# A change to a kernel

A Trainium2 kernel in raw Bass. Each change is traced through the code before it is run; then its result is given, and at the end why.

## The inputs

From the reference program:

~~~python
kernel_name = 'mk_seq_postln_d2_jaxref_r4_7f2bab'
~~~

The reference program's inputs, by name, type and shape:

~~~text
L0_attn_x: float32 [4, 1024, 256]
L0_attn_w_qkv: float32 [768, 256]
L0_attn_w_out: float32 [256, 256]
L0_ffn_W_r: float32 [256, 256]
L0_ffn_W_k: float32 [256, 256]
L0_ffn_W_v: float32 [256, 256]
L0_ffn_mu_r: float32 [256]
L0_ffn_mu_k: float32 [256]
L1_attn_Wq: float32 [256, 256]
L1_attn_bq: float32 [256]
L1_attn_Wk: float32 [256, 256]
L1_attn_bk: float32 [256]
L1_attn_Wv: float32 [256, 256]
L1_attn_bv: float32 [256]
L1_attn_Wo: float32 [256, 256]
L1_attn_bo: float32 [256]
L1_attn_random_features: float32 [16, 64]
L1_ffn_ln1_g: float32 [256]
L1_ffn_ln1_b: float32 [256]
L1_ffn_Wqkv: float32 [256, 768]
L1_ffn_Wproj: float32 [256, 256]
L1_ffn_ln2_g: float32 [256]
L1_ffn_ln2_b: float32 [256]
L1_ffn_Wgate: float32 [256, 8]
L1_ffn_W1: float32 [8, 256, 1024]
L1_ffn_b1: float32 [8, 1024]
L1_ffn_W2: float32 [8, 1024, 256]
L1_ffn_b2: float32 [8, 256]
~~~

## The kernel

This version passes the check below. Parts that the changes do not touch are left out, as marked.

~~~python
from collections import namedtuple
from contextlib import ExitStack
import numpy as np
import concourse.bass as bass
from concourse import mybir
ALU = mybir.AluOpType
ACT = mybir.ActivationFunctionType
AX = mybir.AxisListType
F32 = mybir.dt.float32
BF16 = mybir.dt.bfloat16
U32 = mybir.dt.uint32
P = 128
B, T, D = 4, 1024, 256
NT = T // P
NC = D // P
H, HD = 16, 16
HG = 4
# ... lines 18 to 20 left out
SCALE = HD ** -0.5
# ... lines 22 to 24 left out
RING = 3
RING_COLUMNS = 1536
WQ = P + WINDOW
E_, F_, TOPK = 8, 1024, 2
N = B * T
CAP = 2 * N // E_
NF = F_ // P
CT = CAP // P
# ... lines 33 to 35 left out
BANK = 512
# ... lines 37 to 39 left out
def semaphores(nc, ctx, prefix, names):
    made = {n: ctx.enter_context(nc.semaphore(f"{prefix}_{n}")) for n in names.split()}
    return named(dict(made, all=[h for n, h in made.items() if not n.endswith("_gathered")]))
def dve_chain(dve, sem):
    count = [0]
    def link(ins):
        count[0] += 1
        ins.then_inc(sem, 1)
        dve.wait_ge(sem, count[0])
    return link
# ... lines 50 to 87 left out
        self.bank, self.after, used = {}, {}, {}
# ... lines 89 to 145 left out
class Plan(Planner):
# ... lines 147 to 200 left out
        self.batches, self.batch_of, self.column, self.freed_by = {}, {}, {}, {}
# ... lines 202 to 217 left out
    def describe(self):
        groups, windowed, add = self.groups, self.windowed, self.add
# ... lines 220 to 234 left out
        def prep(j):
            b = self.batch[2 * j]
            rows = (("refill", 1, NC - 1, b) if b else None) if windowed[2 * j] else ("h_take", 1, NC - 1, b)
# ... lines 238 to 259 left out
        def load(g, y=None):
            last = ("power",) + self.last_piece(g - RING, 1) if g >= RING else None
# ... lines 262 to 266 left out
        def unit(g, h):
# ... lines 268 to 278 left out
            last = name("reduce", g, 4 * h + 3, self.pieces(g, *self.key_spans(g, 4 * h + 3)[-1])[-1])
            if h and not windowed[g]:
                add(("least", g, h), "DVE", 0.1, last)
                last = ("least", g, h)
# ... lines 283 to 339 left out
        add = self.add
# ... lines 341 to 452 left out
    def wait_bank(self, pe, x, s):
        y = self.after[x]
        if y is not None and y[0] not in LAYER_KINDS:
            x = self.left_by(y)
            pe.wait_ge({"proj": s.pj_read, "fetch": s.fetched, "max": s.max_read, "rows": s.rows_read, "turn": s.rest_done, "values": s.o_read, "exp": s.exp_done,
# ... lines 458 to 460 left out
    def done(self, eng, s, *x):
        eng.wait_ge(s._asdict()[SIGNAL.get(x[0], x[0])], self.order[x] + 1)
SLOTS_OF = (((0, 1, 2), (3, 4), (5,)), ((0, 3, 5), (1, 4), (2,)))
def attend_and_pass_on(nc, u, s, x_dram, later, early_in, slots_gathered, slots_dram, z_dram, x4_dram):
# ... lines 465 to 496 left out
    def bank_of(*x):
        return u.psum[:, plan.bank[x], :]
    def bank_pair(*x):
        return bank_of(*x).rearrange("p (t d) -> p t d", t=2)
    def half(h):
        return slice(BANK * h, BANK * h + BANK)
    def four(h):
# ... lines 504 to 526 left out
    sem = s._asdict()
    xa = u.xa[:, :, 1:T + 1]
    with nc.Block() as block:
        @block.sync
        def _(sp):
            for x in plan.program["SP"]:
# ... lines 533 to 537 left out
                elif kind == "load":
                    _, g, a, slot, y = x
# ... lines 540 to 547 left out
                elif kind == "spread":
                    _, g, h = x
# ... lines 550 to 578 left out
            for out in s.x3_out, s.x4_out, s.z_out:
                sp.wait_ge(out, 16 * B)
        @block.tensor
        def _(pe):
            for x in plan.program["PE"]:
# ... lines 584 to 694 left out
                elif kind == "fetch":
                    _, y, c, b = x
# ... lines 697 to 710 left out
                elif kind == "max":
# ... lines 712 to 714 left out
                    last = e == P * t + P
# ... lines 716 to 754 left out
                elif kind == "out":
# ... lines 756 to 760 left out
                    ins.then_inc(s.out_ready, 1)
# ... lines 762 to 768 left out
        def _(act):
            link = dve_chain(act, s.act_link)
            def take(b, x, turn, out, gain=None, offset=None):
                _, h, c = x
# ... lines 773 to 776 left out
            for x in plan.program["ACT"]:
                kind = x[0]
                if kind in LAYER_KINDS:
# ... lines 780 to 809 left out
                    elif kind.endswith("_act"):
# ... lines 811 to 816 left out
                        ins = act.activation(places[out][1][:, t, :], places[out][0][:, t, :], ACT.Identity,
                                             scale=w.rstd[:, n, t:t + 1], bias=w.shift[:, n, t:t + 1])
# ... lines 819 to 840 left out
                    elif kind == "q_exp":
                        _, h, c = x
# ... lines 843 to 855 left out
                if kind == "power":
# ... lines 857 to 860 left out
                    if freed and heads[0] == 0:
                        act.wait_ge(s.pv_done, order[("values",) + freed] + 1)
                    act.activation(probs_of((g, h2, t), a, e)[:, heads[0]:heads[-1] + 1, :], bank, ACT.Exp,
                                   scale=SCALE).then_inc(s.exp_done, 1)
# ... lines 865 to 882 left out
                elif kind == "lines":
# ... lines 884 to 886 left out
                    act.activation(u.mrow[n % 2][0:3 * HG, :], rows_bank(("rows",) + x[1:])[0:3 * HG, :], ACT.Copy).then_inc(s.rows_read, 1)
                elif kind == "collect":
                    h2 = x[2]
                    act.wait_ge(s.pv_done, order[plan.final_values(g, h2)] + 1)
                    if g:
                        act.wait_ge(s.out_ready, order[("out", g - 1, h2)] + 1)
# ... lines 893 to 903 left out
                elif kind == "refill":
                    _, y, c, b = x
# ... lines 906 to 911 left out
        def _(dve):
# ... lines 913 to 920 left out
            for x in plan.program["DVE"]:
                kind = x[0]
                if kind in LAYER_KINDS:
# ... lines 924 to 949 left out
                    elif kind.endswith("_scale"):
                        name, h = norm_step(x)
                        w, n = u.norms[norm_of[name]], both(name)
                        root, nt, rstd = (y[:, 0:n, four(h)] for y in (w.root, w.nt, w.rstd))
# ... lines 954 to 1004 left out
                    elif kind == "k1_sum":
# ... lines 1006 to 1009 left out
                        ins = dve.tensor_tensor(u.kfeat[:, half(k)].rearrange("p (t d) -> p t d", t=2), bank_pair("k1", k, b),
                                                u.bk[:, :].unsqueeze(1).broadcast_to([P, 2, D]), ALU.add)
                    elif kind == "k_feat":
                        k = x[1]
                        done(dve, b, "k1_exp", k)
                        ins = dve.scalar_tensor_tensor(u.kfeat[:, half(k)], bank_of("k1", k, b), 1.0, u.kfeat[:, half(k)],
                                                       ALU.min, ALU.max)
                    elif kind == "v1_sum":
                        k = x[1]
                        done(dve, b, "v1", k)
                        ins = dve.tensor_tensor(u.o[:, 2 * k:2 * k + 2, :], bank_pair("v1", k, b),
                                                u.bv[:, :].unsqueeze(1).broadcast_to([P, 2, D]), ALU.add)
                    elif kind == "q_feat":
                        _, h, c = x
                        done(dve, b, "q_low", h, c)
                        ins = dve.scalar_tensor_tensor(xa[:, c, half(h)], bank_of("q1", h, c, b), u.bq_plus[:, c:c + 1],
                                                       xa[:, c, half(h)], ALU.add, ALU.max)
                    elif kind == "kv_mask":
                        done(dve, b, "kv")
                        ins = dve.tensor_tensor(u.kvm[:, :, :], bank_of("kv", b)[:, 0:D].rearrange("p (c x) -> p c x", c=NC),
                                                u.blocks[:, :].unsqueeze(1).broadcast_to([P, NC, P]), ALU.mult)
                    elif kind == "top":
                        done(dve, b, "logits")
                        chained(dve.tensor_copy(u.lg[:, :, :].rearrange("p t e -> p (t e)"), bank_of("logits", b)[:, 0:NT * E_]))
# ... lines 1034 to 1036 left out
                        ins = dve.tensor_tensor(u.gexp[:, :, :], u.lg[:, :, :], u.top[:, :, 0:1].broadcast_to([P, NT, E_]),
                                                ALU.subtract)
                    elif kind == "index":
# ... lines 1040 to 1043 left out
                        for k in range(TOPK):
                            ins = dve.tensor_tensor(u.is_it[:, k, :, :], u.iota[:, :].unsqueeze(1).broadcast_to([P, NT, E_]),
                                                    u.expert[:, k, :].unsqueeze(2).broadcast_to([P, NT, E_]), ALU.is_equal)
                        chained(ins)
                        ins = dve.tensor_tensor(u.chosen[:, :, :], u.is_it[:, 0, :, :], u.is_it[:, 1, :, :], ALU.add)
                    elif kind == "gates":
# ... lines 1050 to 1052 left out
                        for k in range(TOPK):
                            ins = dve.tensor_tensor(u.pick[:, k, :, :], u.is_it[:, k, :, :], u.gexp[:, :, :], ALU.mult)
                        chained(ins)
                        chained(dve.tensor_reduce(u.gate[:, :, :], u.pick[:, :, :, :], AX.X, ALU.add))
                        ins = dve.tensor_tensor(u.gate[:, :, :], u.gate[:, :, :],
                                                u.gsum[:, :].unsqueeze(1).broadcast_to([P, TOPK, NT]), ALU.mult)
                    elif kind == "place":
                        done(dve, b, "position")
                        done(dve, b, "gates")
                        pos = bank_of("position", b)[:, 0:NT * E_].rearrange("p (t e) -> p t e", e=E_)
                        for k in range(TOPK):
                            ins = dve.tensor_tensor(u.pick[:, k, :, :], u.is_it[:, k, :, :], pos, ALU.mult)
# ... lines 1065 to 1068 left out
                        chained(dve.scalar_tensor_tensor(u.place[:, :, :], u.expert[:, :, :], float(CAP), u.place[:, :, :],
                                                      ALU.mult, ALU.add))
                        chained(dve.tensor_scalar(u.keep[:, :, :], u.keep[:, :, :], -DROPPED, DROPPED, ALU.mult, ALU.add))
                        if b:
                            dve.wait_ge(slots_gathered, 16 * TOPK * NT * b)
# ... lines 1074 to 1082 left out
                    continue
                g = x[1]
                n = order[x]
                if kind == "rotate":
                    t = x[2]
                    r = u.psum[:, plan.bank[("proj", g, t)], :]
# ... lines 1089 to 1091 left out
                    dve.tensor_tensor(u.product[n % 2][:, :, :, :],
                                      r[:, 0:256].rearrange("p (a y) -> p a y", a=4).unsqueeze(1).broadcast_to([P, 2, 4, 64]),
                                      u.cossin[:, :, t, :].unsqueeze(2).broadcast_to([P, 2, 4, 64]), ALU.mult
                                      ).then_inc(s.product_done, 1)
                elif kind == "rest":
# ... lines 1097 to 1099 left out
                    dve.tensor_tensor(u.rest[n % 2][:, :, :], turned_bank(g, x[2]), split_of(x[2], 0), ALU.subtract
                                      ).then_inc(s.rest_done, 1)
                elif kind == "reduce":
                    t, (heads, a, e) = x[2:]
                    dve.wait_ge(s.max_ready, n + 1)
                    some = slice(heads[0], heads[-1] + 1)
# ... lines 1106 to 1114 left out
                elif kind == "divide":
                    h2 = x[2]
                    dve.wait_ge(s.out_ready, n + 1)
# ... lines 1118 to 1129 left out
                    r = u.psum[:, plan.bank[("out",) + x[1:]], :].rearrange("p (t h x) -> p t h x", t=4, h=HG)
                    chained(dve.reciprocal(u.rden[:, :, :], r[:, :, :, HD]))
                    k = HG * HD * plan.place_of(g)
                    dve.tensor_tensor(
                        o_of(g)[:, 4 * h2:4 * h2 + 4, k:k + HG * HD].rearrange("p t (h d) -> p t h d", h=HG),
                        r[:, :, :, 0:HD], u.rden[:, :, :].unsqueeze(3).broadcast_to([P, 4, HG, HD]),
                        ALU.mult).then_inc(s.out_read, 1)
        @block.gpsimd
        def _(pool):
            link = dve_chain(pool, s.chain)
            def parts_of_maxima(n, g, h):
# ... lines 1141 to 1147 left out
                parts = u.mparts[n % 2][:, 0:4 * 3 * HG].rearrange("p (t x) -> p t x", t=4)
                part = [parts[:, :, HG * i:HG * i + HG].rearrange("p t h -> p h t") for i in range(3)]
                rest = u.mrest[:, :].rearrange("p (h t) -> p h t", t=4)
                link(pool.tensor_copy(part[0], m))
                link(pool.tensor_tensor(rest, m, part[0], ALU.subtract))
                link(pool.tensor_copy(part[1], rest))
                pool.tensor_tensor(part[2], rest, part[1], ALU.subtract).then_inc(s.m_parts, 1)
                pool.wait_ge(s.m_parts, n + 1)
            none = pool.to_reg(0.0)
            for x in plan.program["POOL"]:
                kind = x[0]
                if kind in LAYER_KINDS:
                    x, b = x[:-1], x[-1]
                    if kind == "scatter":
                        _, k, t = x
                        done(pool, b, "place")
                        pool.indirect_dma_start(
                            out=slots_dram, out_offset=bass.IndirectOffsetOnAxis(ap=u.write_at[:, k, t:t + 1], axis=0),
                            in_=u.entry[:, k, t, :], in_offset=None, bounds_check=E_ * CAP - 1, oob_is_err=False
                        ).then_inc(slots_gathered, 16)
                        continue
# ... lines 1169 to 1171 left out
                    elif kind == "square":
                        _, h, c = x
                        done(pool, b, "relu", h, c)
                        ins = pool.tensor_tensor(u.xk[:, c, :], u.xk[:, c, :], u.xk[:, c, :],
                                                 ALU.mult)
# ... lines 1177 to 1180 left out
                    elif kind == "residual":
                        h = x[1]
                        done(pool, b, "x2_turn", h, 1)
                        ins = pool.tensor_tensor(u.src[:, four(h), :], u.src[:, four(h), :],
                                                 u.bo[:, :].unsqueeze(1).broadcast_to([P, 4, D]), ALU.add)
                    elif kind == "q_low":
                        _, h, c = x
                        done(pool, b, "q_exp", h, c)
                        ins = pool.tensor_scalar(xa[:, c, half(h)], xa[:, c, half(h)], 1.0, None, ALU.min)
                    ins.then_inc(sem[SIGNAL.get(kind, kind)], 1)
                    continue
                n = order[x]
                if x[0] == "clear":
                    _, g, h2, t = x
# ... lines 1195 to 1197 left out
                    for n, (y, z, ahead) in enumerate(edges):
                        block = probs_of(x[1:], a, e, y, z)
                        ins = pool.affine_select(out=block, in_=block, pattern=[[0, HG], [1 if ahead else -1, z - y]],
# ... lines 1201 to 1203 left out
                        if n + 1 < len(edges):
                            link(ins)
                    ins.then_inc(s.cleared, 1)
                elif x[0] == "parts":
# ... lines 1208 to 1219 left out
                elif x[0] == "low":
                    pool.wait_ge(s.mid_done, n + 1)
                    pool.tensor_tensor(split_of(x[2], 2), u.rest[n % 2][:, :, :], split_of(x[2], 1), ALU.subtract
                                       ).then_inc(s.low_done, 1)
ORDER = tuple([(0, True)] * NG + [x for b in range(B - 1) for x in [(b + 1, True)] * NG + [(b, False)] * NG] +
              [(B - 1, False)] * NG)
ROUND_SEMS = (LAYER_SEMS + " back_ready pj_ready pj_read product_done added turned high_done rest_done mid_done low_done "
            "src_in turned_back fetched back_read rows_ready rows_read max_ready max_read least_done m_parts m_rows0 m_rows1 "
            "exp_ready exp_done cleared pv_done o_read out_ready out_read chain " + " ".join(f"load{n}_in" for n in range(RING + 2)))
def constants():
# ... lines 1230 to 1237 left out
    return {
# ... lines 1239 to 1244 left out
        "c_iota": np.repeat(np.arange(E_, dtype=np.float32)[None], P, 0),
        "c_next_token": (P * np.arange(NT)[None] + p).astype(np.uint32),
        "c_empty": np.repeat(np.stack([N + np.arange(P), 0 * np.arange(P)], 1).reshape(1, 2 * P), E_ * CT, 0).astype(np.uint32),
        "c_spare_rows": np.zeros((P, D), np.float32),
# ... lines 1249 to 1251 left out
def attention_buffers(nc, ctx, u):
# ... lines 1253 to 1256 left out
    sbuf(nc, ctx, u, "src", [P, NT, D])
    sbuf(nc, ctx, u, "xt", [P, NC, T])
    sbuf(nc, ctx, u, "xa", [P, NC, T + 1])
    sbuf(nc, ctx, u, "o", [P, NT, D])
# ... lines 1261 to 1268 left out
    for name, shape, dtype, n in (("product", [P, 2, 4, HG * HD], F32, 2), ("rot", [P, 2, P], F32, 2), ("mparts", [P, 3 * 3 * HG + P], BF16, 2),
                                  ("mrow", [3 * HG, BANK], BF16, 2),
# ... lines 1271 to 1275 left out
def turn_tiles(pe, src, u, s, chunks=range(NC), half_ready=None):
    for h in range(2):
        if half_ready is not None:
            pe.wait_ge(half_ready, h + 1)
        for c in chunks:
            for t in range(4):
                ins = pe.transpose(u.psum[:, 2 * c + h, P * t:P * t + P], src[:, 4 * h + t, P * c:P * c + P], u.id32[:, :])
            ins.then_inc(s.turned, 1)
def take_turned(act, dst, u, s, before, gain=None, offset=None, chunks=range(NC)):
    for h in range(2):
        for n, c in enumerate(chunks):
            act.wait_ge(s.turned, before + len(chunks) * h + n + 1)
            d = dst[:, c, BANK * h:BANK * h + BANK]
            if gain is None:
                act.activation(d, u.psum[:, 2 * c + h, :], ACT.Copy).then_inc(s.taken, 1)
            else:
                act.activation(d, u.psum[:, 2 * c + h, :], ACT.Identity, scale=gain[:, c:c + 1],
                               bias=offset[:, c:c + 1]).then_inc(s.taken, 1)
def pair(x, k):
    return x[:, 2 * k:2 * k + 2, :].rearrange("p t d -> p (t d)")
def scatter_slots(pool, u, slots_dram, gathered):
    for k in range(TOPK):
        for t in range(NT):
            pool.indirect_dma_start(
                out=slots_dram, out_offset=bass.IndirectOffsetOnAxis(ap=u.write_at[:, k, t:t + 1], axis=0),
                in_=u.entry[:, k, t, :], in_offset=None, bounds_check=E_ * CAP - 1, oob_is_err=False
            ).then_inc(gathered, 16)
MOE_SEMS = ("consts_in w0_in w1_in rows_in floats entries_turned entries_taken x0_gathered x1_gathered turned taken "
            "h_ready h_done y_ready y_added y_done summed")
def load_expert(sp, e, u, s, w1_dram, w2_dram):
    sem = (s.w0_in, s.w1_in)[e % 2]
    sp.dma_start(u.w1[e % 2][:, :, :], w1_dram[e:e + 1, :, :].rearrange("o (c p) f -> p (o c) f", p=P)).then_inc(sem, 16)
    sp.dma_start(u.w2[e % 2][:, :, :], w2_dram[e:e + 1, :, :].rearrange("o (n p) d -> p (o n) d", p=P)).then_inc(sem, 16)
def gather_tokens(pool, e, u, s, z_dram):
    for t in range(CT):
        pool.indirect_dma_start(
# ... lines 1312 to 1320 stand in the diff
            sp.dma_start(u.b1[:, :], b1_dram).then_inc(s.consts_in, 16)
            sp.dma_start(u.b2b[:, :, :].rearrange("p e d -> p (e d)"),
                         b2_dram.rearrange("e d -> (e d)").unsqueeze(0).partition_broadcast(P)
                         .rearrange("p o d -> p (o d)")).then_inc(s.consts_in, 16)
            load_expert(sp, 0, u, s, w1_dram, w2_dram)
            sp.wait_ge(slots_gathered, 16 * TOPK * NT * B)
            sp.dma_start(u.slot_rows[:, :, :], slots_dram.rearrange("(r p) o -> r p o", p=P)).then_inc(s.rows_in, 16)
            load_expert(sp, 1, u, s, w1_dram, w2_dram)
# ... lines 1329 to 1355 stand in the diff
                pe.wait_ge(gathered[e % 2], 16 * CT * (e // 2 + 1))
                for h in range(2):
                    for c in range(NC):
                        for t in range(4):
                            ins = pe.transpose(u.psum[:, 4 + 2 * c + h, P * t:P * t + P],
                                               u.xg[e % 2][:, 4 * h + t, P * c:P * c + P], u.id32[:, :])
                        ins.then_inc(s.turned, 1)
            pe.wait_ge(s.floats, 2)
            for x in range(2):
# ... lines 1365 to 1395 stand in the diff
                for h in range(2):
                    for c in range(NC):
                        act.wait_ge(s.turned, 4 * e + 2 * h + c + 1)
                        act.activation(u.xgt[:, c, BANK * h:BANK * h + BANK], u.psum[:, 4 + 2 * c + h, :], ACT.Identity,
                                       scale=u.ln2g[:, c:c + 1], bias=u.ln2b[:, c:c + 1]).then_inc(s.taken, 1)
            act.wait_ge(s.consts_in, 32)
            take(0)
# ... lines 1403 to 1416 stand in the diff
            dve.tensor_copy(u.slot_floats[:, 0, :], u.slot_rows[:, :, 0]).then_inc(s.floats, 1)
            dve.tensor_copy(u.slot_floats[:, 1, :], u.slot_rows[:, :, 1].bitcast(F32)).then_inc(s.floats, 1)
            dve.wait_ge(s.entries_turned, 1)
            dve.tensor_copy(u.ids[:, :], u.psum[:, 0, 0:E_ * CT]).then_inc(s.entries_taken, 1)
            dve.wait_ge(s.entries_turned, 2)
# ... lines 1422 to 1480 stand in the diff
                link(ins)
                for i in range(4 * h, 4 * h + 4):
# ... lines 1483 to 1508 stand in the diff
            ("entry", [P, TOPK, NT, 2], U32), ("write_at", [P, TOPK, NT], U32), ("gate", [P, TOPK, NT], F32),
            ("ln2g", [P, NC], F32), ("ln2b", [P, NC], F32)):
        sbuf(nc, ctx, u, name, shape, dtype)
    u["psum"] = ctx.enter_context(nc.psum_tensor("b_psum", [P, 8, BANK], F32))
def layer_buffers(nc, ctx, u):
    for name in "wout wr wk0 wv0 wq1 wk1 wv1 wo1 wproj".split():
        sbuf(nc, ctx, u, name, [P, NC, D])
    sbuf(nc, ctx, u, "wqkv0", [P, NC, NG, 192])
    sbuf(nc, ctx, u, "wqkv1", [P, NC, NG, 192])
    sbuf(nc, ctx, u, "wgate", [P, NC, E_])
    for name in "mur muk bq bq_plus ln1g ln1b".split():
        sbuf(nc, ctx, u, name, [P, NC])
    sbuf(nc, ctx, u, "one", [P, 1])
    sbuf(nc, ctx, u, "minus", [P, 1])
    for name in "bk bv bo".split():
        sbuf(nc, ctx, u, name, [P, D])
    sbuf(nc, ctx, u, "rft", [64, P])
    sbuf(nc, ctx, u, "blocks", [P, P])
    sbuf(nc, ctx, u, "bg", [P, P])
    for name, shape, dtype in (
            ("topi", [P, NT, 8], U32),
            ("expert", [P, TOPK, NT], F32),
            ("place", [P, TOPK, NT], F32), ("keep", [P, TOPK, NT], F32),
            ("gsum", [P, NT], F32), ("count", [P, E_], F32), ("chosen", [P, NT, E_], BF16), ("before", [P, E_], BF16),
            ("next_token", [P, NT], U32), ("iota", [P, E_], F32), ("upto", [P, P], BF16), ("ones16", [P, P], BF16)):
        sbuf(nc, ctx, u, name, shape, dtype)
    sbuf(nc, ctx, u, "early", [P, NT * D])
    u["xtr"] = u["early"][:, :].rearrange("p (c t) -> p c t", c=NC)
    u["kfeat"] = u["early"][:, :]
    u["dx"], u["xk"] = (u["early"][:, NC * BANK * i:NC * BANK * (i + 1)].rearrange("p (c t) -> p c t", c=NC) for i in range(2))
    u["x3"] = u["early"][:, :].rearrange("p (t d) -> p t d", d=D)
    sbuf(nc, ctx, u, "am", [P, NC, D])
    sbuf(nc, ctx, u, "kvm_mt", [P, 2, NC, P])
    u["kvm"], u["mt"] = u["kvm_mt"][:, 0, :, :], u["kvm_mt"][:, 1, :, :]
    def parts(whole):
        at = [0]
        def some(*shape):
# ... lines 1546 to 1548 left out
            assert at[0] <= NC * D
            names = "abc"[:len(shape)]
            return x.rearrange(f"p ({' '.join(names)}) -> p {' '.join(names)}", **dict(zip(names[1:], shape[1:])))
        return some
    def norm_rows(some):
        return named({"bn": some(NT, 6), "mv": some(NT, 2), **{n: some(2, NT) for n in "var lnv root nt rstd shift".split()}})
    some = parts(u["am"][:, :, :].rearrange("p c x -> p (c x)"))
    u["lg"], u["top"], u["gexp"] = some(NT, E_), some(NT, 8), some(NT, E_)
    u["is_it"] = some(TOPK * NT, E_).rearrange("p (k t) e -> p k t e", k=TOPK)
    some = parts(u["kvm_mt"][:, :, :, :].rearrange("p a c x -> p (a c x)"))
    u["pick"] = some(TOPK * NT, E_).rearrange("p (k t) e -> p k t e", k=TOPK)
    routing = norm_rows(some)
    sbuf(nc, ctx, u, "stats", [P, NT * 8 + 12 * NT])
    u["norms"] = [norm_rows(parts(u["stats"][:, :])), routing]
LATER_WEIGHTS = "wout wr wk0 wv0 wq1 wk1 wv1 wo1 wproj wqkv1".split()
def set_up(nc, ctx, made, a, slots_dram, z_dram, x4_dram, later, early_in):
    u = named(made)
    loaded = ctx.enter_context(nc.semaphore("weights_in"))
    s = semaphores(nc, ctx, "first", "turned taken")
# ... lines 1568 to 1574 left out
    with nc.Block() as block:
        @block.sync
        def _(sp):
            sp.dma_start(u.src[:, :, :], a["x"][0:1, :, :].rearrange("o (t p) d -> p (o t) d", p=P)).then_inc(loaded, 16)
            for n in names:
                sp.dma_start(made[n][:], a[n]).then_inc(loaded, 16)
            sp.dma_start(tables, a["tables"]).then_inc(loaded, 16)
            for n in ("bk", "bv", "bo"):
                sp.dma_start(made[n][:, :], a[n].partition_broadcast(P).rearrange("p o d -> p (o d)")).then_inc(loaded, 16)
            for j in range(P // HD):
                sp.dma_start(u.rft[:, HD * j:HD * j + HD], a["rft"]).then_inc(loaded, 16)
            sp.dma_start(slots_dram.rearrange("(r p) o -> r (p o)", p=P), a["empty"]).then_inc(loaded, 16)
            for dram in (z_dram, x4_dram):
                sp.dma_start(dram[N:N + P, :], a["spare_rows"]).then_inc(loaded, 16)
            sp.dma_start(u.y[:, :, :], a["x"][EARLY:EARLY + 1, :, :].rearrange("o (t p) d -> p (o t) d", p=P)).then_inc(early_in, 16)
            sp.wait_ge(loaded, 16 * (count + 3))
            for n in LATER_WEIGHTS:
                sp.dma_start(made[n][:], a[n]).then_inc(later, 16)
        @block.vector
        def _(dve):
            dve.memset(u.v[:, :, :, :], 1.0)
            dve.memset(u.before[:, :], 0.0)
            dve.memset(u.one[:, :], 1.0)
            dve.memset(u.xa[:, :, 0:1], 0.0)
            dve.memset(u.minus[:, :], -1.0)
            for i in range(2):
                dve.memset(u.mparts[i][:, :], 0.0)
            dve.memset(u.ones16[:, :], 1.0)
            dve.wait_ge(loaded, 16 * (count + 3))
            for i, t in enumerate(bf16_tables):
                part = tables[:, sum(width[:i]):sum(width[:i + 1])]
                dve.tensor_copy(t, part if width[i] == P else part.rearrange("p (h w) -> p h w", h=2))
            dve.tensor_scalar(u.bk[:, :], u.bk[:, :], 1.0, None, ALU.add)
            dve.tensor_scalar(u.bq_plus[:, :], u.bq[:, :], 1.0, None, ALU.add).then_inc(fixed, 1)
            dve.wait_ge(gram, 1)
            dve.tensor_tensor(u.bg[:, :], u.psum[:, 4, 0:P], u.blocks[:, :], ALU.mult).then_inc(fixed, 1)
        @block.gpsimd
        def _(pool):
            for i in range(RING):
                pool.memset(u.qk[i][KS:KS + 32, HG:2 * HG, :], 1.0)
        @block.tensor
        def _(pe):
            pe.wait_ge(loaded, 16 * (count + 3))
            pe.matmul(u.psum[:, 4, 0:P], u.rft[:, :], u.rft[:, :], start=True, stop=True).then_inc(gram, 1)
            turn_tiles(pe, u.src, u, s)
        @block.scalar
        def _(act):
            take_turned(act, u.xa[:, :, 1:T + 1], u, s, 0)
def two_layers(nc, a, out):
    slots_dram = nc.dram_tensor("slots", (E_ * CAP, 2), U32, kind="Internal").ap()
    z_dram = nc.dram_tensor("normed", (N + P, D), F32, kind="Internal").ap()
    x4_dram = nc.dram_tensor("before_last_norm", (N + P, D), F32, kind="Internal").ap()
    with ExitStack() as ctx:
# ... lines 1628 to 1630 left out
        slots_gathered = ctx.enter_context(nc.semaphore("slots_gathered"))
        moe = semaphores(nc, ctx, "moe", MOE_SEMS)
        last = semaphores(nc, ctx, "last", LAST_SEMS)
        nc.scalar.preload_act_table_set("natural_log_exp_and_others")
        with ExitStack() as layer:
# ... lines 1636 to 1638 left out
            later = ctx.enter_context(nc.semaphore("later_weights_in"))
            early_in = ctx.enter_context(nc.semaphore("early_rows_in"))
            set_up(nc, ctx, made, a, slots_dram, z_dram, x4_dram, later, early_in)
            u = named(made)
            attend_and_pass_on(nc, u, rounds, a["x"], later, early_in, slots_gathered, slots_dram, z_dram, x4_dram)
        with ExitStack() as layer:
            made = dict(lasting)
            for i in range(2):
                sbuf(nc, layer, made, f"w1{i}", [P, NC, F_])
                sbuf(nc, layer, made, f"w2{i}", [P, NF, D])
                sbuf(nc, layer, made, f"xg{i}", [P, CT, D])
            for q in range(4):
                sbuf(nc, layer, made, f"ye{q}", [P, 2, D])
            for n, count in (("w1", 2), ("w2", 2), ("xg", 2), ("ye", 4)):
                made[n] = [made[f"{n}{i}"] for i in range(count)]
            sbuf(nc, layer, made, "b2b", [P, E_, D])
            sbuf(nc, layer, made, "xgt", [P, NC, CAP])
            sbuf(nc, layer, made, "hid", [P, NF, CAP])
            sbuf(nc, layer, made, "slot_rows", [E_ * CT, P, 2], U32)
            sbuf(nc, layer, made, "slot_floats", [E_ * CT, 2, P])
            sbuf(nc, layer, made, "ids", [P, E_ * CT], U32)
            sbuf(nc, layer, made, "slot_gates", [P, E_ * CT])
            sbuf(nc, layer, made, "b1", [P, E_ * NF])
            sbuf(nc, layer, made, "rows", [P, B * NT, D])
            sbuf(nc, layer, made, "last_bn", [P, B * NT, 6])
            sbuf(nc, layer, made, "last_mv", [P, B * NT, 2])
# ... lines 1665 to 1673 stand in the diff
    x = {k: np.asarray(v) for k, v in inputs.items()}
    def rows(w):
        return np.ascontiguousarray(w.reshape(NC, P, -1).transpose(1, 0, 2))
    def cols(v):
        return np.ascontiguousarray(v.reshape(-1, P).T)
    def grouped(w):
        return np.ascontiguousarray(w.reshape(NC, P, 3, NG, HG * HD).transpose(1, 0, 3, 2, 4).reshape(P, NC, NG, 192))
    by_head = x["L1_ffn_Wqkv"].reshape(D, H, 3, HD).transpose(0, 2, 1, 3)
    arrays = {
        "x": x["L0_attn_x"],
        "wqkv0": grouped(x["L0_attn_w_qkv"].T.reshape(D, 3, H, HD)),
        "wout": rows(x["L0_attn_w_out"].T), "wr": rows(x["L0_ffn_W_r"].T), "wk0": rows(x["L0_ffn_W_k"].T),
        "wv0": rows(x["L0_ffn_W_v"].T), "mur": cols(x["L0_ffn_mu_r"]), "muk": cols(x["L0_ffn_mu_k"]),
        "wq1": rows(x["L1_attn_Wq"]), "wk1": rows(x["L1_attn_Wk"]), "wv1": rows(x["L1_attn_Wv"]),
        "wo1": rows(x["L1_attn_Wo"]), "bq": cols(x["L1_attn_bq"]), "bk": x["L1_attn_bk"][None],
        "bv": x["L1_attn_bv"][None], "bo": x["L1_attn_bo"][None],
        "rft": np.ascontiguousarray(x["L1_attn_random_features"].T),
        "ln1g": cols(x["L1_ffn_ln1_g"]), "ln1b": cols(x["L1_ffn_ln1_b"]),
        "ln2g": cols(x["L1_ffn_ln2_g"]), "ln2b": cols(x["L1_ffn_ln2_b"]),
        "wqkv1": grouped(by_head), "wproj": rows(x["L1_ffn_Wproj"]), "wgate": rows(x["L1_ffn_Wgate"]),
        "W1": x["L1_ffn_W1"], "b1": cols(x["L1_ffn_b1"]), "W2": x["L1_ffn_W2"], "b2": x["L1_ffn_b2"],
    }
    for name, table in constants().items():
        arrays[name[2:]] = table
    nc = bacc.Bacc("TRN2", target_bir_lowering=False, num_devices=1)
    sent, a = {}, {}
    for name, v in arrays.items():
        sent["in_" + name] = np.ascontiguousarray(v)
        a[name] = nc.dram_tensor("in_" + name, v.shape, mybir.dt.from_np(v.dtype), kind="ExternalInput").ap()
    out = nc.dram_tensor("out", (B, T, D), F32, kind="ExternalOutput").ap()
    two_layers(nc, a, out)
    return run(nc, [sent], core_ids=[0]).results[0]["out"]
~~~

## The check

Each version is built for the chip and then run in the instruction-level simulator with its race detector on. The run must end, and the outputs must be finite and agree with the reference within bounds. A version can fail by a data race, a semaphore race, a deadlock, NaN or inf, wrong values, a read of memory that it has not written, or a refusal by the build. The simulator fills memory that was never written with NaN and refuses most reads of bytes that still belong to an earlier tile. The race detector takes semaphore waits and drains, with what follows from them, as order. Queue order serves between TensorE's matmuls and transposes, except in the row-tile case below; on another engine it does not order a compute instruction's write after an earlier compute instruction's read, whatever the distance. It also counts as data races, when nothing orders them, two engines on one PSUM bank and 32-partition quadrant, reads included; two matmuls from different row tiles of one tiling mode into one bank and quadrant; and two Pool instructions in which different Q7 cores both read or both write the same 16 partitions, the cores being counted from each operand's start partition. A wait on an engine's compute instruction covers its earlier compute instructions. Most reads of SBUF or PSUM bytes last written under another tensor's name are refused, padding included.

## Change 1, to the kernel above

~~~diff
--- before.py
+++ after.py
@@ -1312,9 +1312,19 @@
             out=u.xg[e % 2][:, t, :], out_offset=None, in_=z_dram,
             in_offset=bass.IndirectOffsetOnAxis(ap=u.ids[:, CT * e + t:CT * e + t + 1], axis=0),
             bounds_check=N + P - 1, oob_is_err=True).then_inc((s.x0_gathered, s.x1_gathered)[e % 2], 16)
-def experts(nc, u, s, slots_gathered, slots_dram, z_dram, w1_dram, b1_dram, w2_dram, b2_dram, x4_dram):
+LAST_SEMS = ("var_ready ln_done root_ready scale_ready act_ready dve_ready pool_ready out_done chain dve_chain "
+             + " ".join(f"x{h}_in" for h in range(2 * B)))
+HALVES = 2 * B
+def pieces_of(e):
+    return [(0, 1), (2, 3), (4, 5), (6, 7)] if e + 1 < E_ else [(0, 1), (2, 3), (4, 5), (6,), (7,)]
+def bank_of(e, t):
+    return t // 2 if e + 1 < E_ else 4 + t // 2 if t + 1 < CT else 0
+def hidden_order(e):
+    return [(n, h) for n in range(NF) for h in range(2)] if e + 1 < E_ else [(n, h) for h in range(2) for n in range(NF)]
+def experts(nc, u, s, last, slots_gathered, slots_dram, z_dram, w1_dram, b1_dram, w2_dram, b2_dram, x4_dram, out_dram):
     weights_in = (s.w0_in, s.w1_in)
     gathered = (s.x0_gathered, s.x1_gathered)
+    rows_in = [h for n, h in last._asdict().items() if n.startswith("x")]
     with nc.Block() as block:
         @block.sync
         def _(sp):
@@ -1329,27 +1339,53 @@
             for e in range(2, E_):
                 sp.wait_ge(s.y_ready, 4 * (e - 1))
                 load_expert(sp, e, u, s, w1_dram, w2_dram)
+            def rows(dram, h):
+                return dram[BANK * h:BANK * h + BANK, :].rearrange("(t p) d -> p t d", p=P)
+            sp.wait_ge(s.summed, 16 * E_ * CT)
+            for h in range(HALVES):
+                sp.dma_start(u.rows[:, 4 * h:4 * h + 4, :], rows(x4_dram, h)).then_inc(rows_in[h], 16)
+            for h in range(HALVES):
+                for applied in last.act_ready, last.dve_ready, last.pool_ready:
+                    sp.wait_ge(applied, h + 1)
+                sp.dma_start(rows(out_dram.rearrange("b t d -> (b t) d"), h), u.rows[:, 4 * h:4 * h + 4, :]
+                             ).then_inc(last.out_done, 16)
+            sp.wait_ge(last.out_done, 16 * HALVES)
         @block.gpsimd
         def _(pool):
             scatter_slots(pool, u, slots_dram, slots_gathered)
             pool.wait_ge(s.entries_taken, 2)
             gather_tokens(pool, 0, u, s, z_dram)
             gather_tokens(pool, 1, u, s, z_dram)
+            piece = 0
             for e in range(E_):
-                for q in range(4):
-                    pool.wait_ge(s.y_done, 4 * e + q + 1)
-                    for t in range(2):
-                        column = CT * e + 2 * q + t
+                for tiles in pieces_of(e):
+                    piece += 1
+                    pool.wait_ge(s.y_done, piece)
+                    for t in tiles:
+                        column = CT * e + t
                         if column:
                             pool.wait_ge(s.summed, 16 * column)
                         pool.indirect_dma_start(
                             out=x4_dram, out_offset=bass.IndirectOffsetOnAxis(ap=u.ids[:, column:column + 1], axis=0),
-                            in_=u.ye[q][:, t, :], in_offset=None, bounds_check=N + P - 1, oob_is_err=True,
+                            in_=u.ye[t // 2][:, t % 2, :], in_offset=None, bounds_check=N + P - 1, oob_is_err=True,
                             compute_op=ALU.add).then_inc(s.summed, 16)
-                    if q == 0 and e + 2 < E_:
+                    if tiles[0] == 0 and e + 2 < E_:
                         pool.wait_ge(s.turned, 4 * (e + 1))
                         gather_tokens(pool, e + 2, u, s, z_dram)
-            pool.wait_ge(s.summed, 16 * E_ * CT)
+            link = dve_chain(pool, last.chain)
+            for h in range(HALVES):
+                four = slice(4 * h, 4 * h + 4)
+                root, scales = u.last_root[:, four], u.scales[:, four]
+                pool.wait_ge(last.root_ready, h + 1)
+                link(pool.tensor_tensor(scales, root, root, ALU.mult))
+                link(pool.tensor_tensor(scales, scales, u.last_var[:, four], ALU.mult))
+                link(pool.tensor_scalar(scales, scales, -0.5, 1.5, ALU.mult, ALU.add))
+                link(pool.tensor_tensor(scales, scales, root, ALU.mult))
+                link(pool.tensor_tensor(u.shifts[:, four], u.last_mv[:, four, 0], scales, ALU.mult))
+                pool.tensor_scalar(u.shifts[:, four], u.shifts[:, four], -1.0, None, ALU.mult).then_inc(last.scale_ready, 1)
+                i = 4 * h + 2
+                pool.tensor_scalar(u.rows[:, i, :], u.rows[:, i, :], u.last_mv[:, i, 0:1], u.scales[:, i:i + 1],
+                                   ALU.subtract, ALU.mult).then_inc(last.pool_ready, 1)
         @block.tensor
         def _(pe):
             def turn(e):
@@ -1365,31 +1401,44 @@
                 pe.transpose(u.psum[:, x, 0:E_ * CT], u.slot_floats[:, x, :], u.id32[0:E_ * CT, 0:E_ * CT]
                              ).then_inc(s.entries_turned, 1)
             turn(0)
+            def hidden(e, k, n, h):
+                if n == 0:
+                    pe.wait_ge(s.taken, 4 * e + 2 * h + 2)
+                if k >= 4:
+                    pe.wait_ge(s.h_done, 16 * e + k - 3)
+                elif e:
+                    pe.wait_ge(s.y_added, 4 * (e - 1) + k + 1)
+                for c in range(NC):
+                    ins = pe.matmul(u.psum[:, k % 4, :], u.w1[e % 2][:, c, P * n:P * n + P],
+                                    u.xgt[:, c, BANK * h:BANK * h + BANK], start=(c == 0), stop=(c == NC - 1))
+                ins.then_inc(s.h_ready, 1)
+            def values(e, tiles):
+                for t in tiles:
+                    for n in range(NF):
+                        ins = pe.matmul(u.psum[:, bank_of(e, t), D * (t % 2):D * (t % 2) + D], u.hid[:, n, P * t:P * (t + 1)],
+                                        u.w2[e % 2][:, n, :], start=(n == 0), stop=(n == NF - 1))
+                ins.then_inc(s.y_ready, 1)
             for e in range(E_):
                 pe.wait_ge(weights_in[e % 2], 32 * (e // 2 + 1))
-                for n in range(NF):
-                    for h in range(2):
-                        k = 2 * n + h
-                        if n == 0:
-                            pe.wait_ge(s.taken, 4 * e + 2 * h + 2)
-                        if k >= 4:
-                            pe.wait_ge(s.h_done, 16 * e + k - 3)
-                        elif e:
-                            pe.wait_ge(s.y_added, 4 * (e - 1) + k + 1)
-                        for c in range(NC):
-                            ins = pe.matmul(u.psum[:, k % 4, :], u.w1[e % 2][:, c, P * n:P * n + P],
-                                            u.xgt[:, c, BANK * h:BANK * h + BANK], start=(c == 0), stop=(c == NC - 1))
-                        ins.then_inc(s.h_ready, 1)
                 if e + 1 < E_:
+                    for k, (n, h) in enumerate(hidden_order(e)):
+                        hidden(e, k, n, h)
                     turn(e + 1)
+                    pe.wait_ge(s.h_done, 16 * (e + 1))
+                    for tiles in pieces_of(e):
+                        values(e, tiles)
+                    continue
+                parts = list(enumerate(hidden_order(e)))
+                for k, (n, h) in parts[:NF + 2]:
+                    hidden(e, k, n, h)
+                pe.wait_ge(s.h_done, 16 * e + NF)
+                for tiles in pieces_of(e)[:2]:
+                    values(e, tiles)
+                for k, (n, h) in parts[NF + 2:]:
+                    hidden(e, k, n, h)
                 pe.wait_ge(s.h_done, 16 * (e + 1))
-                for q in range(4):
-                    for t in range(2):
-                        for n in range(NF):
-                            ins = pe.matmul(u.psum[:, q, D * t:D * t + D],
-                                            u.hid[:, n, P * (2 * q + t):P * (2 * q + t + 1)], u.w2[e % 2][:, n, :],
-                                            start=(n == 0), stop=(n == NF - 1))
-                    ins.then_inc(s.y_ready, 1)
+                for tiles in pieces_of(e)[2:]:
+                    values(e, tiles)
         @block.scalar
         def _(act):
             def take(e):
@@ -1403,14 +1452,28 @@
             for e in range(E_):
                 if e:
                     act.wait_ge(s.y_ready, 4 * e)
-                for n in range(NF):
-                    for h in range(2):
-                        k = 2 * n + h
-                        act.wait_ge(s.h_ready, 16 * e + k + 1)
-                        act.activation(u.hid[:, n, BANK * h:BANK * h + BANK], u.psum[:, k % 4, :], ACT.Gelu,
-                                       bias=u.b1[:, NF * e + n:NF * e + n + 1]).then_inc(s.h_done, 1)
+                for k, (n, h) in enumerate(hidden_order(e)):
+                    act.wait_ge(s.h_ready, 16 * e + k + 1)
+                    act.activation(u.hid[:, n, BANK * h:BANK * h + BANK], u.psum[:, k % 4, :], ACT.Gelu,
+                                   bias=u.b1[:, NF * e + n:NF * e + n + 1]).then_inc(s.h_done, 1)
                 if e + 1 < E_:
                     take(e + 1)
+            def apply(h):
+                act.wait_ge(last.scale_ready, h + 1)
+                for i in range(4 * h, 4 * h + 2):
+                    ins = act.activation(u.rows[:, i, :], u.rows[:, i, :], ACT.Identity, scale=u.scales[:, i:i + 1],
+                                         bias=u.shifts[:, i:i + 1])
+                ins.then_inc(last.act_ready, 1)
+            act.preload_act_table_set("natural_log_exp_and_others")
+            for h in range(HALVES):
+                four = slice(4 * h, 4 * h + 4)
+                act.wait_ge(last.var_ready, h + 1)
+                act.activation(u.last_ln[:, four], u.last_var[:, four], ACT.Ln).then_inc(last.ln_done, 1)
+                act.wait_ge(last.ln_done, h + 1)
+                act.activation(u.last_root[:, four], u.last_ln[:, four], ACT.Exp, scale=-0.5).then_inc(last.root_ready, 1)
+                if h:
+                    apply(h - 1)
+            apply(HALVES - 1)
         @block.vector
         def _(dve):
             dve.wait_ge(s.rows_in, 16)
@@ -1422,59 +1485,29 @@
             dve.tensor_copy(u.slot_gates[:, :], u.psum[:, 1, 0:E_ * CT]).then_inc(s.entries_taken, 1)
             dve.wait_ge(s.entries_taken, 2)
             dve.wait_ge(s.consts_in, 32)
+            piece = 0
             for e in range(E_):
-                for q in range(4):
-                    dve.wait_ge(s.y_ready, 4 * e + q + 1)
+                for tiles in pieces_of(e):
+                    piece += 1
+                    n, t = len(tiles), tiles[0]
+                    y = u.ye[t // 2][:, t % 2:t % 2 + n, :]
+                    dve.wait_ge(s.y_ready, piece)
                     if e:
-                        dve.wait_ge(s.summed, 16 * (CT * (e - 1) + 2 * q + 2))
-                    dve.tensor_tensor(u.ye[q][:, :, :], u.psum[:, q, :].rearrange("p (t d) -> p t d", t=2),
-                                      u.b2b[:, e:e + 1, :].broadcast_to([P, 2, D]), ALU.add).then_inc(s.y_added, 1)
-                    dve.wait_ge(s.y_added, 4 * e + q + 1)
-                    for t in range(2):
-                        column = CT * e + 2 * q + t
-                        ins = dve.tensor_scalar(u.ye[q][:, t, :], u.ye[q][:, t, :], u.slot_gates[:, column:column + 1],
+                        dve.wait_ge(s.summed, 16 * (CT * (e - 1) + tiles[-1] + 1))
+                    dve.tensor_tensor(y, u.psum[:, bank_of(e, t), :].rearrange("p (t d) -> p t d", t=2)[:, t % 2:t % 2 + n, :],
+                                      u.b2b[:, e:e + 1, :].broadcast_to([P, n, D]), ALU.add).then_inc(s.y_added, 1)
+                    dve.wait_ge(s.y_added, piece)
+                    for i, t in enumerate(tiles):
+                        ins = dve.tensor_scalar(y[:, i, :], y[:, i, :], u.slot_gates[:, CT * e + t:CT * e + t + 1],
                                                 None, ALU.mult)
                     ins.then_inc(s.y_done, 1)
-LAST_SEMS = ("var_ready ln_done root_ready scale_ready out_ready other_ready out_done chain "
-             + " ".join(f"x{h}_in" for h in range(2 * B)))
-def last_norm(nc, u, s, x4_dram, out_dram):
-    halves = 2 * B
-    rows_in = [h for n, h in s._asdict().items() if n.startswith("x")]
-    with nc.Block() as block:
-        @block.sync
-        def _(sp):
-            def rows(dram, h):
-                return dram[BANK * h:BANK * h + BANK, :].rearrange("(t p) d -> p t d", p=P)
-            for h in range(halves):
-                sp.dma_start(u.rows[:, 4 * h:4 * h + 4, :], rows(x4_dram, h)).then_inc(rows_in[h], 16)
-            for h in range(halves):
-                sp.wait_ge(s.out_ready, h + 1)
-                sp.wait_ge(s.other_ready, h + 1)
-                sp.dma_start(rows(out_dram.rearrange("b t d -> (b t) d"), h), u.rows[:, 4 * h:4 * h + 4, :]
-                             ).then_inc(s.out_done, 16)
-            sp.wait_ge(s.out_done, 16 * halves)
-        @block.scalar
-        def _(act):
+            link = dve_chain(dve, last.dve_chain)
             def apply(h):
-                act.wait_ge(s.scale_ready, h + 1)
-                for t in range(2):
-                    i = 4 * h + t
-                    ins = act.activation(u.rows[:, i, :], u.rows[:, i, :], ACT.Identity, scale=u.scales[:, i:i + 1],
-                                         bias=u.shifts[:, i:i + 1])
-                ins.then_inc(s.out_ready, 1)
-            for h in range(halves):
-                four = slice(4 * h, 4 * h + 4)
-                act.wait_ge(s.var_ready, h + 1)
-                act.activation(u.last_ln[:, four], u.last_var[:, four], ACT.Ln).then_inc(s.ln_done, 1)
-                act.wait_ge(s.ln_done, h + 1)
-                act.activation(u.last_root[:, four], u.last_ln[:, four], ACT.Exp, scale=-0.5).then_inc(s.root_ready, 1)
-                if h:
-                    apply(h - 1)
-            apply(halves - 1)
-        @block.vector
-        def _(dve):
-            link = dve_chain(dve, s.chain)
-            def statistics(h):
+                dve.wait_ge(last.scale_ready, h + 1)
+                i = 4 * h + 3
+                dve.tensor_scalar(u.rows[:, i, :], u.rows[:, i, :], u.last_mv[:, i, 0:1], u.scales[:, i:i + 1],
+                                  ALU.subtract, ALU.mult).then_inc(last.dve_ready, 1)
+            for h in range(HALVES):
                 dve.wait_ge(rows_in[h], 16)
                 for i in range(4 * h, 4 * h + 4):
                     ins = dve.bn_stats(u.last_bn[:, i, :], u.rows[:, i, :])
@@ -1483,26 +1516,10 @@
                     ins = dve.bn_aggr(u.last_mv[:, i, :], u.last_bn[:, i, :])
                 link(ins)
                 dve.tensor_scalar(u.last_var[:, 4 * h:4 * h + 4], u.last_mv[:, 4 * h:4 * h + 4, 1], EPS, None, ALU.add
-                                  ).then_inc(s.var_ready, 1)
-            def scale(h):
-                four = slice(4 * h, 4 * h + 4)
-                root, half = u.last_root[:, four], u.scales[:, four]
-                dve.wait_ge(s.root_ready, h + 1)
-                link(dve.tensor_tensor(half, root, root, ALU.mult))
-                link(dve.tensor_tensor(half, half, u.last_var[:, four], ALU.mult))
-                link(dve.tensor_scalar(half, half, -0.5, 1.5, ALU.mult, ALU.add))
-                link(dve.tensor_tensor(half, half, root, ALU.mult))
-                dve.scalar_tensor_tensor(u.shifts[:, four], u.last_mv[:, four, 0], -1.0, half, ALU.mult, ALU.mult
-                                         ).then_inc(s.scale_ready, 1)
-                for i in range(4 * h + 2, 4 * h + 4):
-                    ins = dve.tensor_scalar(u.rows[:, i, :], u.rows[:, i, :], u.last_mv[:, i, 0:1], u.scales[:, i:i + 1],
-                                            ALU.subtract, ALU.mult)
-                ins.then_inc(s.other_ready, 1)
-            statistics(0)
-            for h in range(1, halves):
-                statistics(h)
-                scale(h - 1)
-            scale(halves - 1)
+                                  ).then_inc(last.var_ready, 1)
+                if h:
+                    apply(h - 1)
+            apply(HALVES - 1)
 def lasting_buffers(nc, ctx, u):
     for name, shape, dtype in (
             ("y", [P, NT, D], F32), ("id32", [P, P], F32),
@@ -1665,9 +1682,7 @@
             for name in "last_var last_ln last_root scales shifts".split():
                 sbuf(nc, layer, made, name, [P, B * NT])
             u = named(made)
-            experts(nc, u, moe, slots_gathered, slots_dram, z_dram, a["W1"], a["b1"], a["W2"], a["b2"], x4_dram)
-            nc.scalar.preload_act_table_set("natural_log_exp_and_others")
-            last_norm(nc, u, last, x4_dram, out)
+            experts(nc, u, moe, last, slots_gathered, slots_dram, z_dram, a["W1"], a["b1"], a["W2"], a["b2"], x4_dram, out)
 def kernel(**inputs):
     import concourse.bacc as bacc
     from concourse.bass_utils import run_bass_kernel_spmd as run
~~~

### Trace

1. Hunks in order.
- H1: `LAST_SEMS` moves up and gains `act_ready dve_ready pool_ready dve_chain`; new `pieces_of`, `bank_of`, `hidden_order`; `experts` takes `last`, `out_dram`.
- H2, SP: waits `summed` 16·64, loads `u.rows`, stores after three semaphores. Pool: scatter-adds go by pieces; the final `summed` wait goes; Pool now computes `scales`, `shifts` and row 4h+2.
- H3, PE: `hidden` and `values` helpers; expert 7 interleaves them, values into banks 4 to 7 and 0.
- H4, ACT: Gelu in `hidden_order`; table preload, Ln, Exp, `apply` on rows 4h, 4h+1.
- H5, DVE: evacuation by pieces; `last_norm` removed; statistics; `apply` on row 4h+3.
- H6: the call of `experts`.

2. Constants. CAP = 2·4096/8 = 1024, CT = 8, NF = 8, HALVES = 8. Pieces: 4 per expert for e = 0..6, 5 for e = 7, 33 in all. For e < 7 `bank_of` is t//2 and k = 2n+h, as before. For e = 7, tiles 0,1 go to bank 4; 2,3 to 5; 4,5 to 6; 6 to 7; 7 to bank 0, columns 256..511.

3. Expert 7, PE hidden. k = 0..7 is h = 0, k = 8..15 is h = 1. k = 0 waits `taken` ≥ 30, k = 8 waits `taken` ≥ 32. Is a bank 0..3 rewritten while it is read? k = 0..3 waits `y_added` ≥ 25..28, DVE's reads of expert 6's banks; k ≥ 4 waits `h_done` ≥ 109+k, the Gelu of k−4. Both are covered.

4. Expert 7, values 0..3 in banks 4 and 5. These banks held `turn(7)`, read by `take(7)` (counts 29..32). They are issued after k = 9, behind PE's wait `taken` ≥ 32 at k = 8, so all four takes are complete. `pe.wait_ge(s.h_done, 16 * e + NF)` = 120 covers Gelu k = 0..7, i.e. `hid` columns 0..511, which tiles 0..3 read. ACT meanwhile writes columns 512..1023 and reads banks 0..3, while DVE reads 4 and 5 after `y_ready` 29, 30. The footprints are disjoint.

5. Values 4..7 follow `h_done` ≥ 128, so every ACT read of bank 0 is over before tile 7 writes it. DVE reads bank 6 at 31, bank 7 at 32, bank 0 at 33, each after its only writer finishes. Within one bank tile 4 stops before tile 5 starts. The Trainium skill, "PSUM — Partial Sum Buffer", states that `first_mm` clears bits and leaves data, so tile 4's finished sum survives. DVE slices: t = 6 gives `[:, 0:1, :]` of bank 7, t = 7 gives `[:, 1:2, :]` of bank 0, matching `D * (t % 2)`.

6. Deadlock in expert 7? Hidden k = 10 waits `h_done` ≥ 119, already met. ACT waits `y_ready` ≥ 28 and `h_ready` in the same order that PE issues. DVE piece 32 waits `summed` ≥ 16·55, piece 33 ≥ 16·56; both come from expert 6's columns 48..55. No cycle forms.

7. `ye` and `summed`. Pool waits `summed` ≥ 16·column before each scatter-add, so only one is in flight and counts are unambiguous. Piece (6,) overwrites `ye[3][:, 0]`, last read by column 54, complete at 16·55. SP's wait for 1024 is the full total, ordering the `x4_dram` loads after every add.

8. Pool scale chain, h = 0. `root_ready` ≥ 1 follows ACT's wait on `var_ready`, which covers DVE's `last_mv` and `last_var` writes. All operands are SBUF, which GpSimd may use. The five `link` calls make Pool wait on `last.chain` for 1..5. The fourth writes the final `scales` and is waited on (count 4). The `shifts` negation follows link 5.

9. Neighbouring Pool instructions without a wait: the `shifts` negation, `.then_inc(last.scale_ready, 1)`, and then `pool.tensor_scalar(u.rows[:, i, :], u.rows[:, i, :], u.last_mv[:, i, 0:1], u.scales[:, i:i + 1], ...)`. Data: the second reads `scales` (link 4), `last_mv`, and row 2, whose `bn_stats` read precedes `var_ready`; it does not touch `shifts`. Core rule: do different Q7 cores serve the same 16 partitions? Every operand starts at partition 0 over 128 partitions, so core k serves partitions 16k..16k+15 in both. The Trainium skill, "GPSIMD Engine Reference", confines the hazard to partitions that a different core wrote. No such pair exists here. The next trip's first instruction writes `scales[:, 4:8]`, disjoint from column 2 being read.

10. Pool's earlier neighbours. The removed `pool.wait_ge(s.summed, ...)` is replaced transitively: `root_ready` follows `var_ready`, `rows_in`, and SP's `summed` wait.

11. ACT. `apply(h)` waits `scale_ready` ≥ h+1, which covers the final `scales` and `shifts`; rows 4h, 4h+1 were read by `bn_stats` before `var_ready`, upstream of that wait. Exp follows `ln_done`. The preload stands after the last Gelu and before Ln. It was earlier called as `nc.scalar.preload_act_table_set` outside a block; whether the block's `act` handle treats it alike is not in the printed lines, and the handle is used for every other ScalarE call in the block.

12. DVE and cycles. Order: statistics(0), statistics(1), apply(0), statistics(2), apply(1), and so on. apply(0) needs `scale_ready` 1, from `root_ready` 1, from `var_ready` 1, all upstream. ACT trip h = 2 waits `var_ready` 3, which DVE gives after apply(0); that needs only ACT trip 0. ACT trip 1 ends in apply(0), same need. Last: ACT trip 7 needs `var_ready` 8, given after DVE apply(5), which needs ACT trip 5. The chain advances. DVE's write to row 4h+3 after its own `bn_stats` read is ordered by `link(ins)`.

13. Semaphores. `last.chain` is now incremented by Pool alone (40) and `last.dve_chain` by DVE alone (16). `act_ready`, `dve_ready`, `pool_ready` each have one producer, counting 1..8; SP waits for all three before storing four rows. `rows_in` picks names starting with "x": eight, one per load. `LAST_SEMS` grows by two names; the full total cannot be formed from the printed lines. No SBUF is added.

14. Values. scales = root·(1.5 − 0.5·var·root²), shifts = −mean·scales, as before. Rows 4h..4h+3 are each normalised once: two by ACT, one by Pool, one by DVE.

15. Weighing. No unordered access, cycle or wrong index appears. The riskiest new access is the early values write into banks 4 and 5, closed by `pe.wait_ge(s.taken, 4 * e + 2 * h + 2)` at k = 8; next is tile 7 in bank 0, closed by `pe.wait_ge(s.h_done, 16 * (e + 1))`. Residual risk is a build refusal over Pool's pointer-scalar instruction or the in-block preload. The forecast is a pass.

Verdict before the run: it passes the check (chance of passing: 77 in 100).

### Result

The version passed the check.

## Why change 1 passed

A near version failed with a data race:

~~~text
PsumBankConflict: PSUM bank conflict (core 0): DVE READ(b_psum) and the earlier PE WRITE(b_psum) both use PSUM bank 7, partitions 0-31, and nothing orders them: the earlier instruction is PE instruction #7779 and engine DVE is only synchronized with PE instructions through #7771.
Prior Instruction I-27031 :  PE Matmult out=[dt.float32@b_psum_set+3840:[[4096, 128], [1, 256]]] in=[dt.float32@b_w21_set+1792:[[2048, 128], [1, 256]], dt.float32@b_hid_set+8064:[[8192, 128], [1, 128]]] start_tensor_calc=False stop_tensor_calc=True tile_size=(128, 128) tile_position=(0, 0)  update:S[moe_y_ready]++1
[cut]
~~~

From that version to this one:

~~~diff
--- before.py
+++ after.py
@@ -1319,5 +1319,5 @@
     return [(0, 1), (2, 3), (4, 5), (6, 7)] if e + 1 < E_ else [(0, 1), (2, 3), (4, 5), (6,), (7,)]
 def bank_of(e, t):
-    return t // 2 if e + 1 < E_ else 4 + t // 2
+    return t // 2 if e + 1 < E_ else 4 + t // 2 if t + 1 < CT else 0
 def hidden_order(e):
     return [(n, h) for n in range(NF) for h in range(2)] if e + 1 < E_ else [(n, h) for h in range(2) for n in range(NF)]
~~~

The weakest place is the split of expert 7's last pair into pieces `(6,)` and `(7,)`. DVE reads tile 6 after `dve.wait_ge(s.y_ready, piece)` with piece 32, while PE goes straight on to tile 7. The rule, stated by the Trainium skill, "PSUM — Partial Sum Buffer", and applied by the message: two engines on one bank and quadrant collide even at disjoint columns.

The tail `if t + 1 < CT else 0` in `bank_of` sends tile 7 to bank 0, so bank 7 holds only tile 6. Bank 0 is free: `pe.wait_ge(s.h_done, 16 * (e + 1))` = 128 covers its last Gelu read, and DVE reads it at piece 33.

The near version used `4 + t // 2`, giving bank 7 for both tiles. In the message, output offset 3840 = 7·512 + 256 is the second half of bank 7; `hid` offset 8064 = 7·1024 + 7·128 and `w21` offset 1792 = 7·256 give n = 7, t = 7: tile 7's last matmul. DVE was synchronized through #7771, eight instructions before #7779, which fits the end of tile 6. Two-tile pieces share a bank safely because `y_ready` rises only after both tiles. Behaviour on a chip: not run.

The trace in hindsight. Step 5 decided it: bank 7 read at 32 and bank 0 at 33, each after its writer ends, with `h_done` ≥ 128 freeing bank 0. Step 15 ranked this access second and named only the ACT side; the near version shows that the live risk was PE against DVE in bank 7. Step 11 rested on a guess about the in-block `preload_act_table_set`, and step 13 left the semaphore total open. The pass settles those two and the Pool pointer-scalar doubt for the build and the simulator.

To carry over. When a change splits a PSUM evacuation into smaller pieces with one signal each, check which bank PE writes next while the reader works on the piece just signalled; disjoint columns of one bank and quadrant still collide.
